# A change to a kernel

A Trainium2 kernel in raw Bass. Each change is traced through the code before it is run; then its result is given, and at the end why.

## The inputs

From the reference program:

~~~python
kernel_name = 'mk_recurrent_d2_jaxref_r8_cbd5b3'
~~~

The reference program's inputs, by name, type and shape:

~~~text
L0_attn_hidden_states: float32 [2, 1024, 128]
L0_attn_Wq: float32 [128, 128]
L0_attn_bq: float32 [128]
L0_attn_Wk: float32 [128, 128]
L0_attn_bk: float32 [128]
L0_attn_Wv: float32 [128, 128]
L0_attn_bv: float32 [128]
L0_attn_Wo: float32 [128, 128]
L0_attn_bo: float32 [128]
L0_attn_rel_emb: float32 [257, 8]
L0_attn_M: float32 [16, 8, 8]
L0_attn_z: float32 [16, 8]
L0_attn_gate_alpha: float32 []
L0_ffn_gate_w: float32 [32, 128]
L0_ffn_gate_bias: float32 [32]
L0_ffn_w_gate: float32 [32, 64, 128]
L0_ffn_w_up: float32 [32, 64, 128]
L0_ffn_w_down: float32 [32, 128, 64]
L0_ffn_sh_gate: float32 [128, 128]
L0_ffn_sh_up: float32 [128, 128]
L0_ffn_sh_down: float32 [128, 128]
L1_attn_Wqkv: float32 [128, 384]
L1_attn_Wproj: float32 [128, 128]
L1_attn_lambda_q1: float32 [64]
L1_attn_lambda_k1: float32 [64]
L1_attn_lambda_q2: float32 [64]
L1_attn_lambda_k2: float32 [64]
L1_ffn_Wqkv: float32 [6, 128, 3072]
L1_ffn_q_scale: float32 [6, 64]
L1_ffn_k_scale: float32 [6, 64]
L1_ffn_Wo: float32 [6, 1024, 128]
L1_ffn_ln_g: float32 [6, 128]
L1_ffn_ln_b: float32 [6, 128]
L1_ffn_W1: float32 [6, 128, 682]
L1_ffn_b1: float32 [6, 682]
L1_ffn_W2: float32 [6, 341, 128]
L1_ffn_b2: float32 [6, 128]
~~~

## The kernel

This version passes the check below. Parts that the changes do not touch are left out, as marked.

~~~python
from contextlib import ExitStack
import concourse.bass as bass
from concourse import mybir
F32 = mybir.dt.float32
BF16 = mybir.dt.bfloat16
ALU = mybir.AluOpType
ACT = mybir.ActivationFunctionType
AX = mybir.AxisListType
P = 128
B, S, D = 2, 1024, 128
T = B * S
NT = T // P
# ... lines 13 to 26 left out
class Chain:
    def __init__(self, eng, sem, start=0, per=0, turn=None):
        self.eng, self.sem, self.n, self.per, self.turn, self.start = eng, sem, start, per, turn, start
    def value(self):
        return self.n if self.turn is None else self.turn * self.per + self.n
# ... lines 32 to 35 left out
    def end(self):
        assert self.turn is None or self.n - self.start == self.per, (self.n - self.start, self.per)
# ... lines 38 to 264 left out
LEAD = 18
# ... lines 266 to 271 left out
def ring_positions():
    at = []
    for m in range(LEAD, LEAD + TILES):
        at.append(("tile", 2 * m))
        at.append(("tile", 2 * m + 1))
        if m in TURN_AFTER:
            at.append(("turn", TURN_AFTER[m]))
    return at
RING_AT = ring_positions()
TILE_POS = {x: i for i, (kind, x) in enumerate(RING_AT) if kind == "tile"}
TURN_POS = {x: i for i, (kind, x) in enumerate(RING_AT) if kind == "turn"}
MAXRING = 3
assert len(RING_AT) % MAXRING == 0 and 2 * LEAD % MAXRING == 0
# ... lines 285 to 290 left out
def pair_tiles(p, J):
    first = LEAD + WINDOWS + sum(TILES_J) * p + sum(TILES_J[:J])
    return range(first, first + TILES_J[J])
def stage_attention0(nc, d, vaug, ident):
    with Stage(nc, "attn0") as st:
# ... lines 296 to 313 left out
        scored, maxed, merged = st.sem("scored"), st.sem("maxed"), st.sem("merged")
# ... lines 315 to 325 left out
        def _(sp):
# ... lines 327 to 349 left out
                    e, c = quad // 2, quad % 2
                    sp.dma_start(d["o0"][2 * n + e, :, c * CH:(c + 1) * CH],
                                 ob[32 * quad:32 * quad + HD + 1, slot, :]).then_inc(stored[slot], 16)
            def next_km(g, x):
                sp.wait_ge(maxed, 2 * TILES * g + 2 * ST * (x - 1))
                load_km(GH * g + x, x % 2)
            def next_ka(g, p):
                sp.wait_ge(qk_done, GP * UNITS0 * g + UNITS0 * (p + 1) + 1)
                load_ka(GP * g + p + 2, p % 2)
            load_km(0, 0)
            for h in range(0, GH, 2):
                for r in first_row:
                    sp.dma_start(qg[r:r + NK, 0, h:h + 2, :], d["qp"][h:h + 2, :, :].rearrange("h r s -> r h s")
                                 ).then_inc(q_first[h // 2], 16)
                if h == 0:
                    load_km(1, 1)
            for r in first_row:
                sp.dma_start(relpack[r:r + KROWS, :], d["relp"]).then_inc(consts, 16)
            load_ka(0, 0)
            load_ka(1, 1)
            next_km(0, 2)
            next_km(0, 3)
            with sp.Fori(0, NG // 2) as it:
                for s in range(2):
                    g = 2 * it + s
                    sp.wait_ge(qk_done, GP * UNITS0 * g + 1)
                    load_q(g + 1, 1 - s)
                    load_rows(GP * g, s, 0)
                    next_km(g, 4)
                    next_km(g, 5)
                    load_rows(GP * g + 1, s, 1)
                    next_km(g, 6)
                    next_km(g, 7)
                    load_rows(GP * g + 2, s, 2)
                    next_ka(g, 0)
                    store(GP * g, 0)
                    next_km(g, 8)
                    next_ka(g, 1)
                    store(GP * g + 1, 1)
                    next_km(g, 9)
                    load_rows(GP * g + 3, s, 3)
                    next_km(g, 10)
                    next_ka(g, 2)
                    store(GP * g + 2, 0)
                    next_km(g, 11)
                    next_ka(g, 3)
                    store(GP * g + 3, 1)
            for slot in range(2):
                sp.wait_ge(stored[slot], 16 + 64 * 2 * NG)
                sp.wait_ge(ka_loaded[slot], 64 * (2 * NG + 1))
                sp.wait_ge(km_loaded[slot], 32 * (GH // 2 * NG + 2))
                sp.wait_ge(q_loaded[slot], 32 * (NG // 2))
        @block.gpsimd
        def _(pool):
            def copy_values(n, slot):
                pool.tensor_copy(vh[:, slot, :, :, 0:HD + 1], vaug[:, bass.ds(2 * n, 2), :, :]).then_inc(v_copied, 1)
            pool.memset(vh[:], 0.0).then_inc(zeroed, 1)
            pool.wait_ge(zeroed, 1)
            copy_values(0, 0)
            copy_values(1, 1)
            with pool.Fori(0, GP * NG // 2 - 1) as i:
                for s in range(2):
                    pool.wait_ge(pv_done, ST * (2 * i + 1 + s) + 2)
                    pool.sem_inc(pool_begun, 1)
                    copy_values(2 * i + 2 + s, s)
        @block.tensor
        def _(pe):
            def claim(g, pos):
                if pos < MAXRING:
                    pe.wait_ge(maxed, 2 * TILES * g + 2 * LEAD - MAXRING + pos + 1)
                else:
                    kind, x = RING_AT[pos - MAXRING]
                    if kind == "tile":
                        pe.wait_ge(maxed, 2 * TILES * g + x + 1)
                    else:
                        pe.wait_ge(rows_ready, GP * g + x + 1)
            def max_tile(g, s, m):
                head, u = m // ST, m % ST
                buf = s if head < GH else 1 - s
                if u == 0:
# ... lines 430 to 442 stand in the diff
            def turn_rows(g, p):
                pos = TURN_POS[p]
                claim(g, pos)
                pe.wait_ge(merged, GP * g + p + 1)
                pe.transpose(ps[0:2 * ST, MAXB + pos % MAXRING, 0:P], mcol[:, p % 2, 0, :], ident[:]).then_inc(rows_turned, 1)
            def next_max(g, s, m):
                max_tile(g, s, m)
                if m in TURN_AFTER:
                    turn_rows(g, TURN_AFTER[m])
            def windows(g, s, w):
                blk, D_ = w // 3, w % 3
                lo, hi = max(D_ - 1, 0), ST - (1 if D_ == 0 else 0)
                width = (hi - lo) * GH
                for half in range(2):
                    q = 2 * w + half
                    if q < RING:
                        pe.wait_ge(exp_done, GP * UNITS0 * g + 1)
                    else:
                        pe.wait_ge(win_copied, 2 * WINDOWS * g + q - RING + 1)
                for u in range(8):
                    for half in range(2):
                        ii = 16 * blk + 8 * half + u
                        mm = pe.matmul(ps[:, (2 * w + half) % RING, u * width:(u + 1) * width],
                                       relpack[rel_rows[half], 255 - P * (D_ - 1) - ii:][:, 0:P],
                                       qg[rel_rows[half], s, :, :].rearrange("p h (t i) -> p t h i", i=P)[:, lo:hi, :, ii],
                                       start=True, stop=True)
                        if u == 7:
                            mm.then_inc(win_done, 1)
            def scores(g, s, p, a):
                J, e, c = a // 4, (a // 2) % 2, a % 2
                unit = UNITS0 * p + a
                if unit >= RING:
                    pe.wait_ge(exp_done, GP * UNITS0 * g + unit - RING + 2)
                elif unit == 0:
                    pe.wait_ge(win_copied, 2 * WINDOWS * (g + 1))
                if a == 0:
                    pe.wait_ge(ka_loaded[p % 2], 64 * (2 * g + p // 2 + 1))
                    pe.wait_ge(rows_loaded[p % 2], 64 * (2 * g + p // 2 + 1))
                near = (max(J - 1, 0) * P, min(J + 2, ST) * P)
                for v, lo, hi in ((1, 0, near[0]), (0, *near), (2, near[1], S)):
                    lo, hi = max(lo, c * CH), min(hi, (c + 1) * CH)
                    if lo < hi:
                        mm = pe.matmul(ps[:, unit % RING, lo - c * CH:hi - c * CH],
                                       ka[score_rows[c], p % 2, e, v, J * P:(J + 1) * P],
                                       qg[score_rows[c], s, 2 * p + e, lo:hi], start=True, stop=True)
                mm.then_inc(qk_done, 1)
            def weigh(g, p, J):
                pe.wait_ge(exp_done, GP * UNITS0 * g + UNITS0 * p + 4 * J + 5)
                if J == 0:
                    pe.wait_ge(v_copied, GP * g + p + 1)
                    pe.wait_ge(out_copied, GP * g + p + 1)
                for e in range(2):
                    for c in range(2):
                        quad = 32 * (2 * e + c)
                        mm = pe.matmul(ps[quad:quad + VW, OUT, :], vh[:, p % 2, e, J, :],
                                       pr[:, (4 * J + 2 * e + c) % 8, :], start=(J == 0), stop=(J == ST - 1),
                                       skip_group_check=True, tile_position=(0, quad))
                mm.then_inc(pv_done, 1)
            pe.sem_inc(qk_done, 1)
            pe.sem_inc(pv_done, 2)
            for m in range(LEAD):
                if m % (2 * ST) == 0:
                    pe.wait_ge(q_first[m // (2 * ST)], 32)
                max_tile(0, 0, m)
            pe.wait_ge(consts, 16 * 2)
            for x in range(GH // 2):
                pe.wait_ge(q_first[x], 32)
            with pe.Fori(0, NG // 2) as it:
                for s in range(2):
                    g = 2 * it + s
                    for w in range(WINDOWS):
                        windows(g, s, w)
                        next_max(g, s, LEAD + w)
                    for p in range(GP):
                        for J in range(ST):
                            scores(g, s, p, 4 * J)
                            scores(g, s, p, 4 * J + 1)
                            tiles = pair_tiles(p, J)
                            next_max(g, s, tiles[0])
                            scores(g, s, p, 4 * J + 2)
                            if J:
                                weigh(g, p, J - 1)
                            elif p:
# ... lines 526 to 531 left out
        def _(act):
            def negate_rows(g, p):
                act.wait_ge(rows_turned, GP * g + p + 1)
                act.mul(mrow[:, p % 2, :], ps[0:2 * ST, MAXB + TURN_POS[p] % MAXRING, 0:P], -1.0).then_inc(rows_ready, 1)
# ... lines 536 to 540 left out
            with act.Fori(0, NG // 2) as it:
                for s in range(2):
                    g = 2 * it + s
                    act.wait_ge(rel_added, GP * ADDS * g + 1)
                    for w in range(WINDOWS):
# ... lines 546 to 556 left out
                        elif w == 16:
                            negate_rows(g, 1)
                    for p in range(GP):
                        for a in range(UNITS0):
# ... lines 561 to 573 left out
                            elif (p, a) == (2, 14):
# ... lines 575 to 577 left out
        def _(dve):
            def reduce_half(g, m, c):
                half = 2 * m + c
                pos = TILE_POS[half] if m >= LEAD else half
                dve.wait_ge(scored, 2 * TILES * g + half + 1)
                dve.tensor_reduce(mcol[:, (m // (2 * ST)) % 2, c, m % (2 * ST):m % (2 * ST) + 1],
                                  ps[:, MAXB + pos % MAXRING, :], AX.X, ALU.max).then_inc(maxed, 1)
                if c == 1 and m % (2 * ST) == 2 * ST - 1:
                    slot = (m // (2 * ST)) % 2
                    dve.wait_ge(maxed, 2 * TILES * g + half + 1)
# ... lines 588 to 608 left out
            for m in range(LEAD):
                reduce_tile(0, m)
            with dve.Fori(0, NG // 2) as it:
                for s in range(2):
                    g = 2 * it + s
                    for w in range(WINDOWS):
                        reduce_tile(g, LEAD + w)
# ... lines 616 to 1068 left out
def max_steps():
# ... lines 1070 to 1073 left out
    steps = [full[0], full[1], ("turn", None, None)]
# ... lines 1075 to 1078 left out
STEP_POS = [2 * i - (1 if i > T_STEP else 0) for i in range(len(MAX_STEPS) + 1)]
RING_LEN = STEP_POS[-1]
MAX_UNITS = RING_LEN - 1
assert RING_LEN % RING == 0 and len(MAX_STEPS) == 20 and MAX_STEPS[T_STEP][0] == "turn"
def unit_index(pos):
    return pos if pos < STEP_POS[T_STEP] else pos - 1
def stage_attention1(nc, d, vaug, ident, identb, negmask):
    NKH = B * NK1
    NB = KROWS + 1
    with Stage(nc, "attn1") as st:
# ... lines 1089 to 1104 left out
        scored, maxed, mcol_ready = st.sem("scored"), st.sem("maxed"), st.sem("mcol_ready")
# ... lines 1106 to 1194 left out
        def _(pe):
            def claim(kv, pos, first):
                if first and pos < RING:
                    return
                if pos < RING:
                    pe.wait_ge(maxed, MAX_UNITS * (kv - 1) + unit_index(pos + RING_LEN - RING) + 1)
                elif pos - RING == STEP_POS[T_STEP]:
                    if not first:
                        pe.wait_ge(rows_ready, kv)
                else:
                    pe.wait_ge(maxed, MAX_UNITS * kv + unit_index(pos - RING) + 1)
            def max_step(kv, slot, i, first=False):
                kind, p, u = MAX_STEPS[i]
                pos = STEP_POS[i]
                if kind == "turn":
                    if first:
                        return
                    claim(kv, pos, first)
                    pe.wait_ge(mcol_ready, kv)
                    pe.transpose(ps[0:QPK * ST, MAXB + pos % RING, 0:P], mcol[:].rearrange("p h u -> p (h u)"),
# ... lines 1215 to 1218 left out
                if kind == "diag":
                    for half in range(2):
                        claim(kv, pos + half, first)
                        pe.matmul(ps[:, MAXB + (pos + half) % RING, :], identb[:],
                                  negmask[:, 1, :].unsqueeze(1).broadcast_to((P, 4, P)), start=True, stop=True)
                for half in range(2):
                    bank = ps[:, MAXB + (pos + half) % RING, :]
                    rows = halves[half]
                    if kind != "diag":
                        claim(kv, pos + half, first)
# ... lines 1229 to 1235 left out
                    elif kind == "full":
                        mm = pe.matmul(bank, queries(p, u), keys(0, 4), start=True, stop=True)
                    elif kind == "ones":
# ... lines 1239 to 1242 left out
                    elif kind == "twos":
# ... lines 1244 to 1313 left out
        def _(act):
# ... lines 1315 to 1326 left out
            with act.Fori(0, NKH // 4) as i:
                for s in range(4):
                    kv = 4 * i + s
                    for a in range(UNITS):
# ... lines 1331 to 1341 left out
                        elif a == 15:
                            copy_out(2 * kv + 1, 1, kv)
                        elif a == 16:
# ... lines 1345 to 1347 left out
        def _(dve):
            def reduce_step(kv, slot, i):
                kind, p, u = MAX_STEPS[i]
                if kind == "turn":
                    return
                for half in range(2):
                    pos = STEP_POS[i] + half
                    bank = ps[:, MAXB + pos % RING, :]
# ... lines 1356 to 1359 left out
                    elif kind == "full":
                        src = bank
                        dst = mp[:, slot, 1, 2 * half + p, place(u):place(u) + 1]
                    elif kind == "ones":
                        src = bank.rearrange("p (h u k) -> p h u k", h=2, u=2)
                        dst = mp[:, slot, 2, heads, 4:7:2]
                    elif kind == "twos":
# ... lines 1367 to 1371 left out
                    dve.wait_ge(scored, MAX_UNITS * kv + unit_index(pos) + 1)
                    dve.tensor_reduce(dst, src, AX.X, ALU.max).then_inc(maxed, 1)
            def combine(kv, slot):
                dve.wait_ge(maxed, MAX_UNITS * kv + MAX_UNITS)
# ... lines 1376 to 1504 left out
def stage_transformer(nc, d, ident, identb, yT):
    with Stage(nc, "tr") as st:
# ... lines 1507 to 1620 left out
        def _(pe):
# ... lines 1622 to 1682 left out
            def turn(n, t):
# ... lines 1684 to 1734 left out
            def feed_step(s, L, f, rotated):
# ... lines 1736 to 1738 left out
                elif s == 1:
                    down(k)
                elif s == 2:
                    mean_of(k + 1, 1)
                elif s == 3:
                    variance(k + 1, 1)
                elif s == 4:
                    up(k + 1, 1, L, rotated)
                elif s == 5:
                    down(k + 1)
            def run(n, L, j, first=False, last=False):
                h, b = j // 2, j % 2
                feeding = (j == 3 or j == 0) and not first
                if first:
# ... lines 1753 to 1755 left out
                    turn(0, 0)
                free[0] = (qk_ready, 2) if first else (v_copied, NTT * n + 3)
                free[1] = (qk_ready, 2 * NTT * n + 1)
                for s in range(NQT):
# ... lines 1760 to 1762 left out
                    elif not first:
                        weigh(n - 1, j - 1, NQT - 1)
                    if s in TURN_AT:
                        turn(n, TURN_AT[s])
                    if s in TURN_NEXT_AT and not last:
                        turn(n + 1, TURN_NEXT_AT[s])
# ... lines 1769 to 1797 left out
        def _(act):
# ... lines 1799 to 1854 left out
            def feed_step(s, f):
# ... lines 1856 to 1858 left out
                elif s == 2:
                    center_squares(k + 1, 1)
                elif s == 3:
                    deviations(k + 1, 1)
                elif s == 4:
                    gelus(k + 1)
            def run(n, L, j, first=False, last=False):
# ... lines 1866 to 1874 left out
                for s in range(NQT):
# ... lines 1876 to 1878 left out
                    elif not first:
# ... lines 1880 to 1909 left out
        def _(dve):
# ... lines 1911 to 1981 left out
            def feed_step(s, n, f, b):
# ... lines 1983 to 1985 left out
                elif s == 1:
                    shift_feed(n - 1, b, 1)
                    feed(k, b, 0)
                elif s == 2:
                    center(k + 1, 1)
                    shift_next(k, b, 0)
                elif s == 3:
                    normalize(k + 1, 1)
                elif s == 4:
                    gate(k + 1)
                elif s == 5:
                    feed(k + 1, b, 1)
                    shift_next(k + 1, b, 1)
            def run(n, L, j, first=False, last=False):
# ... lines 2000 to 2004 left out
                for s in range(NQT):
                    if s:
                        outputs(n, s - 1)
                    elif not first:
# ... lines 2009 to 2177 left out
def host_arrays(inputs):
# ... lines 2179 to 2210 left out
    half = np.arange(0, DH, 2, dtype=np.float32)
    pos = np.arange(S, dtype=np.float32)
    freqs = pos[:, None] * (np.float32(1.0) / np.float32(10000.0) ** (half / np.float32(DH)))[None, :]
    freqs = np.concatenate([freqs, freqs], -1)
    base = (half + np.float32(0.4 * DH)) / np.float32(1.4 * DH)
    scale = base[None, :] ** ((pos - S // 2) / np.float32(WIN // 2))[:, None]
# ... lines 2217 to 2273 left out
~~~

## The check

Each version is built for the chip and then run in the instruction-level simulator with its race detector on. The run must end, and the outputs must be finite and agree with the reference within bounds. A version can fail by a data race, a semaphore race, a deadlock, NaN or inf, wrong values, a read of memory that it has not written, or a refusal by the build. The simulator fills memory that was never written with NaN and refuses most reads of bytes that still belong to an earlier tile.

## Change 1, to the kernel above

~~~diff
--- before.py
+++ after.py
@@ -430,13 +430,16 @@
                     pe.wait_ge(km_loaded[head % 2], 32 * (GH // 2 * g + head // 2 + 1))
                 if m == TILES:
                     pe.wait_ge(q_loaded[1 - s], 32 * ((g - s) // 2 + 1))
+                if m >= LEAD:
+                    pos = TILE_POS[2 * m]
+                    if pos >= MAXRING and "turn" in (RING_AT[pos - MAXRING][0], RING_AT[pos - MAXRING + 1][0]):
+                        claim(g, pos)
+                    claim(g, pos + 1)
+                elif m:
+                    pe.wait_ge(maxed, 2 * m - 1)
                 for c in range(2):
                     half = 2 * m + c
                     pos = TILE_POS[half] if m >= LEAD else half
-                    if m >= LEAD:
-                        claim(g, pos)
-                    elif half >= MAXRING:
-                        pe.wait_ge(maxed, half - MAXRING + 1)
                     pe.matmul(ps[:, MAXB + pos % MAXRING, :], qg[score_rows[c], buf, head % GH, u * P:(u + 1) * P],
                               km[score_rows[c], head % 2, c * CH:(c + 1) * CH], start=True, stop=True
                               ).then_inc(scored, 1)
~~~

### Trace

1. The diff has one hunk, inside `max_tile` on the tensor engine.
   - (a) For `m >= LEAD`, the two per-half `claim(g, pos)` calls become one `claim(g, pos + 1)` ahead of both matmuls. An extra `claim(g, pos)` is made only where ring item `pos-3` or `pos-2` is a turn.
   - (b) For the lead tiles, `wait_ge(maxed, half - MAXRING + 1)` per half becomes a single `wait_ge(maxed, 2 * m - 1)` when `m` is nonzero.
   - The matmuls, the `scored` increments and the banks `MAXB + pos % MAXRING` stay. The semaphores waited on are `maxed` and `rows_ready`.

2. Lead tiles, by hand, where bank = half % 3.
   - m=0 writes halves 0 and 1 in fresh banks, and the old code did not wait there either.
   - m=1: half 2 is fresh. Half 3 reuses half 0's bank and needs `maxed >= 1`; the new wait is 2·1-1 = 1.
   - m=2: half 4 needs 2 and half 5 needs 3; the new wait is 3.
   - m=17: half 34 needs 32 and half 35 needs 33; the new wait is 33.
   - The one wait always equals the stronger of the two old ones.

3. Does a count of 33 really mean that half 31's reduce has finished as well as half 32's? Only `dve.tensor_reduce(...).then_inc(maxed, 1)` is printed as incrementing `maxed`. `reduce_half` runs in half order, and the Trainium skill's PSUM page gives VectorE a strict FIFO queue, with engine-attached increments firing on completion. In that order, 33 increments cannot arrive without the first 33 reduces. The threshold therefore covers both banks.

4. Could the earlier wait in the lead hang? Before tile m the wait needs reduces 0..2m-2. Those need `scored` up to 2m-1, and tiles 0..m-1 have supplied 2m increments. Nothing waits on the tile about to be issued.

5. Ring positions. `ring_positions` appends 2m and 2m+1 side by side, so `pos + 1` is exactly the second half's position. A turn, if any, follows a second half. For a first half at `pos`, the preceding items are one of:
   - tile pair at pos-2 and pos-1, with pos-3 either a second half or a turn;
   - turn at pos-1, tile pair at pos-3 and pos-2.

   So pos-2 is always a tile half, and a turn can only be at pos-3.

6. Ordinary case, pos-3 and pos-2 both tiles. The old waits were x+1 and x'+1, both offset by 2·TILES·g. Ring tiles are consecutive halves, so x' = x+1 and the kept `claim(g, pos + 1)` is the larger by one. It covers the first half's bank.

7. Turn case, pos-3 is a turn. Would `maxed` alone miss the scalar engine's read in `negate_rows`? The condition finds "turn" at `RING_AT[pos - MAXRING][0]` and calls `claim(g, pos)`, which waits `rows_ready >= GP*g + x + 1`. The increment sits on the `act.mul` that reads that bank, so the bank is still guarded. `turn_rows` keeps its own claim.

8. Start of each ring trip.
   - pos=0: the old waits were 2·TILES·g+34 and +35; the new one is +35.
   - If tile 19 begins at pos=2, the old waits are +36, then `claim(3)` on half 36, which is +37; the new one is +37.
   - If a turn sits at pos 2, tile 19 begins at pos 3: item 0 is half 36 and item 1 is half 37, covered as in step 6.
   - Skipping the turn test for pos < 3 loses nothing, because those claims are on `maxed` only. With pos+1 = 3, item 0 is a tile.
   - `RING_AT[pos - MAXRING + 1]` never indexes negatively behind the guard.

9. Can the earlier second-half wait deadlock in the loop? It asks for the reduce of item pos-2, whose matmul precedes this tile in the PE queue. The vector engine reaches that half before this tile's halves. The printed `reduce_half` waits on `scored` for that half, plus a `maxed` wait of its own at pair ends. The remainder of the vector loop is left out, but between the old and new wait points PE issued just one matmul, whose only signal is `scored` for half `pos`, consumed later on the vector queue. The scalar wait at pos-3 was already ahead of that matmul.

10. Semaphore and operand check. No increment is added or removed, thresholds are existing kinds on existing semaphores, and no clear is touched. `pos` is reassigned within the half loop to the same values, so banks and operands are unchanged.

11. The riskiest access is the first-half matmul, which no longer has its own claim in the ordinary case. It is closed by `claim(g, pos + 1)`, one count higher on `maxed`, with the turn case retained by the explicit condition. No fault was found; the forecast is that the version passes.

Verdict before the run: it passes the check (chance of passing: 96 in 100).

### Result

The version passed the check. It also gave the right result on a Trainium2 chip.

## Why change 1 passed

A near version failed with a data race:

~~~text
PsumBankConflict: PSUM bank conflict (core 0): PE WRITE(attn0_ps) and the earlier Activation READ(attn0_ps) both use PSUM bank 6, partitions 0-31, and nothing orders them: the earlier instruction is Activation instruction #24 and engine PE is only synchronized with Activation instructions through #21.
Prior Instruction I-4416 : ACT Activation wait:S[attn0_rows_turned]>=R[Activation_tmp_4413] out=[dt.bfloat16@attn0_mrow_set:[[256, 16], [1, 128]]] in=[dt.float32@attn0_ps_set+3072:[[4096, 16], [1, 128]], 0, -1, 0] func=ActivationFunctionType.Identity  update:S[attn0_rows_ready]++1
[cut]
~~~

From that version to this one:

~~~diff
--- before.py
+++ after.py
@@ -432,5 +432,8 @@
                     pe.wait_ge(q_loaded[1 - s], 32 * ((g - s) // 2 + 1))
                 if m >= LEAD:
-                    claim(g, TILE_POS[2 * m + 1])
+                    pos = TILE_POS[2 * m]
+                    if pos >= MAXRING and "turn" in (RING_AT[pos - MAXRING][0], RING_AT[pos - MAXRING + 1][0]):
+                        claim(g, pos)
+                    claim(g, pos + 1)
                 elif m:
                     pe.wait_ge(maxed, 2 * m - 1)
~~~

The likeliest break was a tile whose first half reuses the bank a turn used three positions earlier. That bank's last reader is not the vector engine but `act.mul(mrow[:, p % 2, :], ps[0:2 * ST, MAXB + TURN_POS[p] % MAXRING, 0:P], -1.0).then_inc(rows_ready, 1)`. A `maxed` count says nothing of that read. The condition `"turn" in (RING_AT[pos - MAXRING][0], ...)` detects the case, and `claim(g, pos)` then waits on `rows_ready`.

The near version had only `claim(g, TILE_POS[2 * m + 1])`, the second half's claim. Its message names a PE write and an Activation read of `attn0_ps` in bank 6. The Activation instruction waits on `attn0_rows_turned`, updates `attn0_rows_ready` and writes `attn0_mrow_set`: this is `negate_rows`. PE was synchronized only through Activation #21, while the read is #24. Adding the turn claim orders them.

Everywhere else the two dropped waits are implied: the halves are consecutive, so the second claim asks for one more `maxed` count than the first, and in the lead `2 * m - 1` equals the old second-half wait. The rule, that two engines must be ordered on a PSUM bank and quadrant, comes from the Trainium skill's PSUM page and from the message.

The trace in hindsight. The forecast was right. Step 7 decided it: it asked whether `maxed` alone misses the scalar read and closed it with `claim(g, pos)`. Steps 2, 6 and 8 recount correctly: 1, 3 and 33 in the lead; 34 and 35 at position 0; 36 and 37 at position 2. Step 5 lists the possible layouts as a tile pair at pos-2 and pos-1, or "turn at pos-1, tile pair at pos-3 and pos-2". Its conclusion, "pos-2 is always a tile half", holds in both. Step 9 leaned on the left-out remainder of the vector loop for its order; the pass settles the deadlock doubt for this version. The near version's message confirms the hazard of step 7.

To carry over. When per-bank waits of a PSUM ring are merged into the later one, check for each slot which engine last read it: a larger count on one semaphore covers earlier slots freed through that semaphore, not one freed by another engine through another, unless the engine that raises the count had itself waited for that read.
